# A change to a kernel

A Trainium2 kernel in raw Bass. Each change is traced through the code before it is run; then its result is given, and at the end why.

## The inputs

From the reference program:

~~~python
kernel_name = 'mk_conv_seq_d1_conv_nhwc768_r4_406329'
_drawn_inputs = setup_inputs
def setup_inputs(seed: int=0):
    np.random.seed(seed)
    _w = jnp.asarray
    def _rec_inputs():
        import jax
        import jax.numpy as jnp
        _gk = jax.random.key(seed)
        x = -0.0002221 + 1 * jax.random.normal(jax.random.fold_in(_gk, 1), (8, 16, 16, 192), jnp.float32)
        return x
    x = _rec_inputs()
    def _L0_conv_setup():
        import jax, jax.numpy as jnp
        import numpy as np
        B, H, W, C = (8, 16, 16, 192)
        HEADS = 12
        KD = C // HEADS
        WS = 14
        MLP_DIM = 768
        EPS = 1e-06
        def layer_norm(x, g, b):
            mu = jnp.mean(x, axis=-1, keepdims=True)
            var = jnp.var(x, axis=-1, keepdims=True)
            return (x - mu) * jax.lax.rsqrt(var + EPS) * g + b
        key = jax.random.key(seed)
        ks = jax.random.split(key, 10)
        s = 0.02
        return {'x': jax.random.normal(ks[0], (B, H, W, C), jnp.float32), 'ln1_g': jnp.ones((C,), jnp.float32), 'ln1_b': jnp.zeros((C,), jnp.float32), 'qkv_w': jax.random.normal(ks[1], (C, 3 * C), jnp.float32) * s, 'qkv_b': jnp.zeros((3 * C,), jnp.float32), 'proj_w': jax.random.normal(ks[2], (C, C), jnp.float32) * s, 'proj_b': jnp.zeros((C,), jnp.float32), 'rel_h': jax.random.normal(ks[3], (2 * WS - 1, KD), jnp.float32) * s, 'rel_w': jax.random.normal(ks[4], (2 * WS - 1, KD), jnp.float32) * s, 'ln2_g': jnp.ones((C,), jnp.float32), 'ln2_b': jnp.zeros((C,), jnp.float32), 'mlp_w1': jax.random.normal(ks[5], (C, MLP_DIM), jnp.float32) * s, 'mlp_b1': jnp.zeros((MLP_DIM,), jnp.float32), 'mlp_w2': jax.random.normal(ks[6], (MLP_DIM, C), jnp.float32) * s, 'mlp_b2': jnp.zeros((C,), jnp.float32)}
    _L0_conv_all = _L0_conv_setup()
    _L0_conv_in = {k: v for k, v in _L0_conv_all.items() if k in ('ln1_g', 'ln1_b', 'qkv_w', 'qkv_b', 'proj_w', 'proj_b', 'rel_h', 'rel_w', 'ln2_g', 'ln2_b', 'mlp_w1', 'mlp_b1', 'mlp_w2', 'mlp_b2')}
    del _L0_conv_all
    return {'x': x, 'L0_conv_ln1_g': _L0_conv_in['ln1_g'], 'L0_conv_ln1_b': _L0_conv_in['ln1_b'], 'L0_conv_qkv_w': _L0_conv_in['qkv_w'], 'L0_conv_qkv_b': _L0_conv_in['qkv_b'], 'L0_conv_proj_w': _L0_conv_in['proj_w'], 'L0_conv_proj_b': _L0_conv_in['proj_b'], 'L0_conv_rel_h': _L0_conv_in['rel_h'], 'L0_conv_rel_w': _L0_conv_in['rel_w'], 'L0_conv_ln2_g': _L0_conv_in['ln2_g'], 'L0_conv_ln2_b': _L0_conv_in['ln2_b'], 'L0_conv_mlp_w1': _L0_conv_in['mlp_w1'], 'L0_conv_mlp_b1': _L0_conv_in['mlp_b1'], 'L0_conv_mlp_w2': _L0_conv_in['mlp_w2'], 'L0_conv_mlp_b2': _L0_conv_in['mlp_b2']}
def setup_inputs(seed=0):
    import zlib
    import numpy as np
    out = dict(_drawn_inputs(seed))
    spreads = {'L0_conv_ln1_g': (1.0, 0.6),
     'L0_conv_ln1_b': (0.0, 0.8),
     'L0_conv_qkv_b': (0.0, 0.283),
     'L0_conv_proj_b': (0.0, 0.1),
     'L0_conv_ln2_g': (1.0, 0.6),
     'L0_conv_ln2_b': (0.0, 0.8),
     'L0_conv_mlp_b1': (0.0, 0.279),
     'L0_conv_mlp_b2': (0.0, 0.1)}
    factors = {'L0_conv_qkv_w': 6.735, 'L0_conv_rel_h': 8.0, 'L0_conv_rel_w': 8.0}
    for name, (base, spread) in spreads.items():
        noise = np.random.default_rng([zlib.crc32(name.encode()), seed]).standard_normal(out[name].shape)
        drawn = base * np.exp(spread * noise) if base else spread * noise
        out[name] = jnp.asarray(drawn.astype(out[name].dtype))
    for name, factor in factors.items():
        out[name] = (out[name] * factor).astype(out[name].dtype)
    return out
~~~

## The kernel

This version passes the check below. Parts that the changes do not touch are left out, as marked.

~~~python
from contextlib import ExitStack
import concourse.bass as bass
from concourse import mybir
F32 = mybir.dt.float32
F32R = mybir.dt.float32r
ACT = mybir.ActivationFunctionType
ALU = mybir.AluOpType
AX = mybir.AxisListType
B, H, W, C = 8, 16, 16, 192
HEADS = 12
KD = C // HEADS
WS = 14
MLP = 768
EPS = 1e-6
NIMG = H * W
T = B * NIMG
P = 128
NT = T // P
CHUNK = 512
NCH = T // CHUNK
WIN = WS * WS
HALF = WIN // 2
SIDE = WS * (W - WS)
REST = NIMG - WIN
MAIN = B * WIN
PAIR = 2 * REST
# ... lines 27 to 30 left out
R_MASK = R_BIAS + 4 * WS
R_MAX = R_MASK + 6
ROWS = R_MAX + 2
# ... lines 34 to 46 stand in the diff
    x_tiles = x.rearrange("b h w c -> (b h w) c").rearrange("(t p) c -> p t c", p=P)
    out_tiles = out.rearrange("b h w c -> (b h w) c").rearrange("(t p) c -> p t c", p=P)
    with ExitStack() as ctx:
        base = -(-nc.sbuf_base // 32) * 32
        def room(at, *tensors):
            placed = []
            for name, shape, *dt in tensors:
                placed.append(nc.alloc_sbuf_tensor_at(name, shape, dt[0] if dt else F32, offset=at))
                n = 4
                for k in shape[1:]:
                    n *= k
                at += -(-n // 32) * 32
            assert at <= nc.sbuf_usable_end, (at, nc.sbuf_usable_end)
            return at, placed
# ... lines 61 to 71 stand in the diff
        split, (hl0, hl1, hl2, bias8, bias4) = room(
            end, ("hl0", [P, 2, T]), ("hl1", [P, 2, KCOLS]), ("hl2", [P, 2, KCOLS]), ("bias8", [P, 2, 2, T]),
            ("bias4", [P, 2, T]))
# ... lines 75 to 85 stand in the diff
        _, (reld8, reld4) = room(split, ("reld8", [P, 2, 2 * WS - 1, A8]), ("reld4", [P, 2, 2 * WS - 1, HEADS - A8]))
        htw = (bias8[:, 0, 0], bias8[:, 1, 0])
# ... lines 88 to 95 stand in the diff
            "w_in", "rel_in", "rel_zero", "x0_in", "x1_in", "x2_in", "x3_in", "kst_in", "qst_in", "ops_const", "bs_ready", "v_ones",
            "var_ready", "std_ready", "rstd_ready", "xn_ready", "tp_done", "ht0_ready", "ht1_ready",
            "proj_done", "xf_ready", "hi_ready", "lo_ready", "bias_done", "bhi_ready", "blo_ready",
# ... lines 99 to 105 stand in the diff
        o_in = [s["o_in"], s["o_in1"]]
        const_in = [s["c0_in"], s["c1_in"], s["c2_in"]]
        x_in = [s["x0_in"], s["x1_in"], s["x2_in"], s["x3_in"]]
        G1A, B1A, G1B, B1B, G2A, B2A, G2B, B2B = range(8)
        BQKV = 8
        BM1 = 11
        SCL = 17
# ... lines 113 to 116 left out
        def bias_views(v):
            kind, b = v // 4, v % 4
            r0, r1 = (0, 112) if kind < 2 else (0, 56) if kind == 2 else (64, 120)
            bank = ps[r0:r1, 4 + v % 4, :].rearrange("p (j i t) -> p j i t", j=4, i=B)
# ... lines 121 to 132 left out
            if kind % 2 == 0:
                src = (bank[:, 0:n, :, 0:WS], bank[:, 0:n, :, WS:W], bank[:, 2:4])
# ... lines 135 to 141 stand in the diff
            def load_x(c):
                sp.dma_start(xt[:, c % 2], x_tiles[:, 4 * c:4 * c + 4, :]).then_inc(x_in[c], 16)
            load_x(0)
            sp.dma_start(ident[:], ident_in).then_inc(s["w_in"], 16)
            sp.dma_start(vec[:], vectors).then_inc(s["w_in"], 16)
# ... lines 147 to 165 left out
            def load_operands(h):
# ... lines 167 to 177 left out
                src = hl[tk][rk:rk + KD]
                sp.dma_start(k[0:2 * KD], src[:, 0:1].to_broadcast([KD, 2, KCOLS])).then_inc(sl, 16)
                sp.dma_start(k[2 * KD:R_BIAS], src[:, 1]).then_inc(sl, 16)
                if h == 0:
                    sp.wait_ge(s["bhi_ready"], 8)
                    sp.wait_ge(s["blo_ready"], 8)
                if h == A8:
                    sp.wait_ge(s["bhi_ready"], 16)
                    sp.wait_ge(s["blo_ready"], 16)
                for a_ in range(2):
                    if h < A8:
                        src = bias8[h:h + A8 * (WS - 1) + 1:A8, a_]
                    else:
# ... lines 191 to 207 stand in the diff
                sp.wait_ge(s["tp_done"], 2 * (c - 1))
# ... lines 209 to 211 left out
            load_operands(1)
# ... lines 213 to 237 stand in the diff
            sp.wait_ge(s["y_out"], 16 * (NT // 2))
        @block.gpsimd
        def _(pool):
            g = nc.gpsimd
            n_chain = [0]
            def after(ins):
                n_chain[0] += 1
                ins.then_inc(s["chain_pool"], 1)
                pool.wait_ge(s["chain_pool"], n_chain[0])
            def normalise(c):
                pool.wait_ge(x_in[c], 16)
                pool.wait_ge(s["rstd_ready"], c + 1)
                for k in range(4):
                    t = 4 * c + k
                    g.tensor_scalar(xt[:, c % 2, k], xt[:, c % 2, k], rstd[:, t:t + 1], nmr[:, t:t + 1],
                                    ALU.mult, ALU.add).then_inc(s["xn_ready"], 1)
# ... lines 254 to 276 left out
            def pads(m, n):
                b_ = bs[:, m:m + 1].to_broadcast([P, WIN])
                g.tensor_copy(hi[m][:, PADS:KCOLS].bitcast(F32R), b_).then_inc(s["pads_ready"], 1)
                pool.wait_ge(s["pads_ready"], 2 * n + 1)
                g.tensor_tensor(lo[m][:, PADS:KCOLS].bitcast(F32R), b_, hi[m][:, PADS:KCOLS],
                                ALU.subtract).then_inc(s["pads_ready"], 1)
# ... lines 283 to 295 stand in the diff
                    c = t // 4
                    pool.wait_ge(s["xn2_ready"], t + 1)
                    g.tensor_tensor(xres[:, 4 * c:4 * c + 4], xres[:, 4 * c:4 * c + 4],
                                    rb[:, 1:2].to_broadcast([P, 4, C]), ALU.add).then_inc(s["xb2_ready"], 1)
        @block.scalar
        def _(act):
# ... lines 302 to 305 left out
            def channels0(c):
                act.wait_ge(s["tp_done"], 2 * c + 1)
                a.activation(ht0[:, c * CHUNK:(c + 1) * CHUNK], ps[:, c % 2, :], ACT.Identity,
                             scale=vec[:, G1A:G1A + 1], bias=vec[:, B1A:B1A + 1]).then_inc(s["ht0_ready"], 1)
# ... lines 310 to 330 left out
            def shifts(h):
# ... lines 332 to 338 stand in the diff
                if h == 0 and gi == 0:
                    act.wait_ge(s["blo_ready"], 16)
                b0 = 2 + 2 * (n % 2)
                if gi < 4:
                    k = 4 * h + gi
                    if k >= 2:
                        act.wait_ge(s["pv_done"], 6 * ((k - 2) // 4) + (k - 2) % 4 + 1)
                    a.activation(pm[:, gi % 2], ps[0:HALF, b0:b0 + 2, 0:2 * WIN], ACT.Exp).then_inc(s["exp_done"], 1)
                elif gi == 4:
                    if h:
                        act.wait_ge(s["pv_done"], 6 * h)
# ... lines 350 to 381 stand in the diff
            n_chain = [0]
            def after(ins):
                n_chain[0] += 1
                ins.then_inc(s["chain_dve"], 1)
                dve.wait_ge(s["chain_dve"], n_chain[0])
# ... lines 387 to 393 left out
            def rstd_of(t0, t1):
                after(v_.reciprocal(rstd[:, t0:t1], std[:, t0:t1]))
                return v_.scalar_tensor_tensor(nmr[:, t0:t1], mv[:, t0:t1, 0], -1.0, rstd[:, t0:t1], ALU.mult, ALU.mult)
# ... lines 397 to 432 left out
                            v_.tensor_copy(o, i).then_inc(s["htw_ready"], 1)
# ... lines 434 to 455 left out
            for u in range(10):
                dve.wait_ge(s["v_done"], u + 1)
                n = HALF if u < 8 else PAIR
                src = ps[0:n, u % 4, 0:2 * C].rearrange("p (k h d) -> p k h d", k=2, h=HEADS)
                dst = v_main[:, 2 * u:2 * u + 2] if u < 8 else v_rest[:, 2 * (u - 8):2 * (u - 8) + 2]
# ... lines 461 to 464 left out
            for v in range(16):
                dve.wait_ge(s["bhi_ready"], v + 1)
                for src, high, low in bias_views(v):
# ... lines 468 to 484 stand in the diff
                n, p_ = nmax[:, h % 2], parts[:, h % 2]
                views = ((n[:, 0:2 * B], p_[:, 0:2 * B], p_[:, 2 * B:4 * B]),
# ... lines 487 to 492 left out
                o.then_inc(s["parts_ready"], 1)
            for h in range(HEADS):
# ... lines 495 to 564 stand in the diff
                pe.wait_ge(s["ht0_ready"], c + 1)
                pe.wait_ge(s["ht1_ready"], c + 1)
                for m in range(3):
# ... lines 568 to 570 left out
                    for k, (wt, ht) in enumerate(((wq0, ht0), (wq1, ht1))):
                        o = mm(ps[:, 4 + u % 4, :], wt[:, P * m:P * (m + 1)], ht[:, cols], start=(k == 0), stop=(k == 1))
                    o.then_inc(s["proj_done"], 1)
# ... lines 574 to 580 stand in the diff
            for u in range(10):
                if u < 4:
                    pe.wait_ge(s["ht0_ready"], NCH)
                    pe.wait_ge(s["ht1_ready"], NCH)
                if u == 0:
                    pe.wait_ge(s["htw_ready"], 2 * NCH + 4)
                if u >= 4:
                    pe.wait_ge(s["v_ready"], u - 3)
                for k in range(2):
                    n, c0 = (HALF, HALF * (2 * u + k)) if u < 8 else (PAIR, MAIN + PAIR * (2 * (u - 8) + k))
# ... lines 591 to 596 left out
            for v in range(16):
# ... lines 598 to 603 left out
                src = natural(xf0 if kind < 2 else xf2, 0, B)
                for j in range(4):
                    idx = 4 * b + j
                    shift0 = WS - 1 - idx % WS
                    r = src[:, :, idx, :] if kind in (0, 2) else src[:, :, :, idx]
                    o = mm(ps[part, 4 + v % 4, P * j:P * (j + 1)], table[:, shift0 * nh:(shift0 + WS) * nh], r,
# ... lines 610 to 625 stand in the diff
                        o = mm(ps[0:HALF, bank, WIN * t:WIN * (t + 1)],
                               q[0:R_MASK, WIN * n + HALF * t:WIN * n + HALF * (t + 1)],
                               kk[0:R_MASK, WIN * n:WIN * (n + 1)], start=True, stop=True)
                else:
                    c0 = MAIN + PAIR * (n - B)
                    mm(ps[0:PAIR, bank, 0:PAIR], q[0:R_MAX, c0:c0 + PAIR], kk[0:R_MAX, c0:c0 + PAIR], start=True, stop=True)
                    o = mm(ps[0:PAIR, bank, PAIR:PAIR + WIN], q[0:R_MAX, c0:c0 + PAIR], kk[0:R_MAX, PADS:KCOLS],
                           start=True, stop=True)
# ... lines 634 to 640 stand in the diff
                q, kk, b0 = qop[h % RING], kop[h % RING], 2 + 2 * (n % 2)
                if gi == 0:
                    pe.wait_ge(shift_in[h % 2], 32 * (h // 2 + 1))
                if n >= 2:
                    pe.wait_ge(s["exp_done"], n - 1)
                if h == 0 and gi < 2:
# ... lines 647 to 653 stand in the diff
                                   q[:, WIN * img:WIN * (img + 1)], start=True, stop=True)
# ... lines 655 to 658 left out
                else:
                    for p_ in range(NP):
                        c0 = MAIN + PAIR * p_
# ... lines 662 to 664 left out
            def sums(h, gi):
                pe.wait_ge(s["exp_done"], 6 * h + gi + 1)
                if gi == 0 and h:
                    pe.wait_ge(s["osb_ready"], 2 * h - 1)
                if gi == 4 and h:
                    pe.wait_ge(s["osb_ready"], 2 * h)
# ... lines 671 to 678 stand in the diff
                    for t in range(2):
                        for p_ in range(NP):
                            o = mm(ps[32 * p_:32 * p_ + VD, 7, 0:PAIR], v_pad[:, h, :],
                                   ppad[:, t, PAIR * p_:PAIR * (p_ + 1)], start=(t == 0), stop=False)
                else:
                    for p_ in range(NP):
# ... lines 685 to 744 stand in the diff
                    if u >= 2:
                        pe.wait_ge(s["y_ready"], u - 1)
# ... lines 747 to 758 stand in the diff
            second_layer(NCH - 1)
# ... lines 760 to 783 left out
    for n, (_, _, cls) in enumerate(cols[WIN:WIN + PAIR]):
        q[R_MASK + cls, 2 * WIN + n] = 1.0
    return k[R_BIAS:], q[R_MASK:]
def kernel(**inputs):
# ... lines 788 to 808 left out
    rows = np.zeros((3, C), np.float32)
# ... lines 810 to 823 stand in the diff
    args = {n: nc.dram_tensor(f"in_{n}", a.shape, _mybir.dt.from_np(a.dtype), kind="ExternalInput").ap()
# ... lines 825 to 829 left out
~~~

## The check

Each version is built for the chip and then run in the instruction-level simulator with its race detector on. The run must end, and the outputs must be finite and agree with the reference within bounds. A version can fail by a data race, a semaphore race, a deadlock, NaN or inf, wrong values, a read of memory that it has not written, or a refusal by the build. The simulator fills memory that was never written with NaN and refuses most reads of bytes that still belong to an earlier tile.

## Change 1, to the kernel above

~~~diff
--- before.py
+++ after.py
@@ -34,13 +34,15 @@
 MASKED = -1.0e30
 A8 = 8
 VD = KD + 1
-H0 = P // VD
-D0, D1 = VD * H0, VD * (HEADS - H0)
 QUAD = 2 * WIN + PAIR
 RING = 3
+LEAD = 7
 NMAX = 2 * (2 * B + NP)
 def natural(ap, img0, n):
     return ap[:, img0 * NIMG:(img0 + n) * NIMG].rearrange("p (i h w) -> p i h w", i=n, h=H)
+def images_of(group):
+    first = 4 * (group % 2) + group // 2
+    return first, first + 2
 def rest(ap):
     return ap[:, MAIN:T].rearrange("p (i t) -> p i t", i=B)
 def window_attention_block(nc, x, qkv_w, proj_w, mlp_w1, mlp_w2, vectors, rows, rel, kconst, qconst, selector, ident_in, out):
@@ -61,11 +63,11 @@
         def sem(name):
             return ctx.enter_context(nc.semaphore(name))
         ps = ctx.enter_context(nc.psum_tensor("ps", [P, 8, 512], F32))
-        end, (ident, vec, vbias, bs, stats, mv, var, std, rstd, nmr, nmax, parts, shift,
+        end, (ident, vec, vbias, bs, stats, mv, var, std, rstd, nmr, nmax, parts, shift, den,
               v_main, v_rest, v_pad, kst, qop0, qop1, kop0, kop1) = room(
             base, ("ident", [P, P]), ("vec", [P, 32]), ("vbias", [P, C]), ("bs", [P, 3]), ("stats", [P, NT, 6]),
             ("mv", [P, NT, 2]), ("var", [P, NT]), ("std", [P, NT]), ("rstd", [P, NT]), ("nmr", [P, NT]),
-            ("nmax", [PAIR, 2, NMAX // 2]), ("parts", [PAIR, 2, NMAX]), ("shift", [NMAX, 2, PAIR]),
+            ("nmax", [PAIR, 2, NMAX // 2]), ("parts", [PAIR, 2, NMAX]), ("shift", [NMAX, 2, PAIR]), ("den", [P, QUAD // 2]),
             ("v_main", [HALF, 2 * B, HEADS, VD]), ("v_rest", [PAIR, NP, HEADS, VD]),
             ("v_pad", [HALF, HEADS, VD]), ("kst", [ROWS, 512]), ("qop0", [ROWS, T], F32R), ("qop1", [ROWS, T], F32R),
             ("kop0", [ROWS, KCOLS], F32R), ("kop1", [ROWS, KCOLS], F32R))
@@ -75,11 +77,14 @@
         hl = (hl0, hl1, hl2)
         hi, lo = [a[:, 0] for a in hl], [a[:, 1] for a in hl]
         bias = (bias8[:, 0], bias8[:, 1], bias4)
-        late, (xres, xn2, h20, h21, gl, w10, w11, w2t, wp0, wp1, on0, rb, sel, rec) = room(
-            end, ("xres", [P, NT, C]), ("xn2", [P, NT, C]), ("h20", [P, T]), ("h21", [C - P, T]),
-            ("gl", [P, 2, 6, CHUNK]), ("w10", [P, MLP]), ("w11", [C - P, MLP]), ("w2t", [P, 6, C]), ("wp0", [D0, C]),
-            ("wp1", [D1, C]), ("on0", [P, T]), ("rb", [P, 2, C]), ("sel", [P, 2, P]), ("rec", [P, 2, 2, CHUNK]))
+        late, (xres, xn2, h2h, h2l, h2s, full0, full1, gl, w10, w10h, w10l, w11, w11s, w11l, w2t, wp0, wp1, on0, rb, sel) = room(
+            end, ("xres", [P, NT, C]), ("xn2", [P, NT, C]), ("h2h", [P, 2, CHUNK], F32R), ("h2l", [P, 2, CHUNK], F32R),
+            ("h2s", [P, 2, CHUNK], F32R), ("full0", [P, CHUNK]), ("full1", [C - P, CHUNK]),
+            ("gl", [P, 2, 6, CHUNK]), ("w10", [P, MLP]), ("w10h", [P, MLP], F32R), ("w10l", [P, MLP], F32R),
+            ("w11", [P, MLP]), ("w11s", [P, MLP], F32R), ("w11l", [C - P, MLP], F32R), ("w2t", [P, 6, C]),
+            ("wp0", [P, C]), ("wp1", [C - P, C]), ("on0", [P, T]), ("rb", [P, 2, C]), ("sel", [A8, P]))
         assert late <= split
+        gl_at = end + 2 * 4 * NT * C + 3 * 8 * CHUNK + 2 * 4 * CHUNK
         _, (xt, ht0, ht1, xf0, xf2, xf1, wq0, wq1, relc) = room(
             split, ("xt", [P, 2, 4, C]), ("ht0", [P, T]), ("ht1", [C - P, T]), ("xf0", [P, T]), ("xf2", [P, T]),
             ("xf1", [P, T]), ("wq0", [P, 3 * C]), ("wq1", [C - P, 3 * C]), ("relc", [P, 2, 2 * WS - 1]))
@@ -88,8 +93,9 @@
         _, (qop2, kop2, pm, ppad, prest, osb, ot0, ot1) = room(
             split, ("qop2", [ROWS, T], F32R), ("kop2", [ROWS, KCOLS], F32R), ("pm", [HALF, 2, 2, 2 * WIN]),
             ("ppad", [HALF, 2, B * REST]), ("prest", [PAIR, B * REST]), ("osb", [P, 2, QUAD]),
-            ("ot0", [P, T]), ("ot1", [P, T]))
-        _, (on1,) = room(split, ("on1", [P, T]))
+            ("ot0", [P, T]), ("ot1", [C - P, T]))
+        _, (on1,) = room(split, ("on1", [C - P, T]))
+        rd = nc.alloc_sbuf_tensor_at("rd", [A8, 2, T], F32, offset=gl_at)
         qop, kop = (qop0, qop1, qop2), (kop0, kop1, kop2)
         xf = (xf0, xf1, xf2)
         s = {n: sem(n) for n in (
@@ -99,7 +105,7 @@
             "v_done", "v_ready", "op_in", "op_in1", "op_in2", "s_done", "max_ready", "mt_done", "shift_ready", "shift_in", "shift_in1",
             "st_done", "exp_done", "pv_done", "osb_ready", "o_in", "o_in1", "psum_zero",
             "late_in", "rden_ready", "bc_done", "on_ready", "pr_done", "x2_ready", "st2_var", "st2_std", "st2_rstd", "xn2_ready",
-            "tp2_done", "h20_ready", "h21_ready", "m1_done", "gl_ready", "m2_done", "y_ready", "y_out", "chain_dve", "chain_pool", "xpb_ready", "parts_ready", "xb2_ready", "pads_ready", "c0_in", "c1_in", "c2_in", "reld_ready", "htw_ready",
+            "tp2_done", "h2h_ready", "h2l_ready", "w1_split", "m1_done", "gl_ready", "m2_done", "y_ready", "y_out", "chain_dve", "chain_pool", "xpb_ready", "parts_ready", "rd0_in", "rd1_in", "xb2_ready", "pads_ready", "c0_in", "c1_in", "c2_in", "reld_ready", "htw_ready",
         )}
         op_in = [s["op_in"], s["op_in1"], s["op_in2"]]
         shift_in = [s["shift_in"], s["shift_in1"]]
@@ -135,7 +141,14 @@
             else:
                 src = (bank[:, 0:n, :, 0:WS], bank[:, :, :, WS:H], bank[:, 2:4, :, 0:WS])
             return list(zip(src, places(0), places(1)))[:3 if b == 3 else 2]
+        def score_bank(h, n):
+            return (13 * h + n - (1 if 0 < h and n < 2 else 0)) % 2
+        def max_bank(h):
+            return (13 * h + (14 if h + 1 < HEADS else 12)) % 2
+        def spread_bank(k, j):
+            return (max_bank(HEADS - 1) + 1 + j) % 2
         N_OP = 6 * 16
+        N_LATE = 13 * 16
         block = ctx.enter_context(nc.Block())
         @block.sync
         def _(sp):
@@ -191,17 +204,13 @@
                         n, r0 = HEADS - A8, 64 * a_ + h - A8
                         src = bias4[r0:r0 + n * (WS - 1) + 1:n]
                     sp.dma_start(q[R_BIAS + 2 * WS * a_:R_BIAS + 2 * WS * (a_ + 1)], src).then_inc(sl, 16)
-            def load_shift(h):
-                q = qop[h % RING].bitcast(F32)[R_MAX:ROWS]
-                sp.wait_ge(s["shift_ready"], h + 1)
-                sp.dma_start(q[:, 0:MAIN], shift[0:4 * B, h % 2, 0:HALF]).then_inc(shift_in[h % 2], 16)
-                sp.dma_start(q[:, MAIN:T], shift[4 * B:NMAX, h % 2]).then_inc(shift_in[h % 2], 16)
             def store_heads_output(h):
                 sp.wait_ge(s["osb_ready"], 2 * (h + 1))
-                dst, r0 = (ot0, VD * h) if h < H0 else (ot1, VD * (h - H0))
+                sp.dma_start(den[8 * h:8 * (h + 1)], osb[KD:P:32, h % 2]).then_inc(o_in[h % 2], 16)
+                dst, r0 = (ot0, KD * h) if h < A8 else (ot1, KD * (h - A8))
                 for j in range(4):
-                    sp.dma_start(dst[r0:r0 + VD, QUAD * j:QUAD * (j + 1)],
-                                 osb[32 * j:32 * j + VD, h % 2]).then_inc(o_in[h % 2], 16)
+                    sp.dma_start(dst[r0:r0 + KD, QUAD * j:QUAD * (j + 1)],
+                                 osb[32 * j:32 * j + KD, h % 2]).then_inc(o_in[h % 2], 16)
             sp.wait_ge(s["kst_in"], 32)
             lay_constants(0)
             for c in range(2, NCH):
@@ -213,25 +222,28 @@
             sp.wait_ge(s["bhi_ready"], 16)
             sp.wait_ge(s["blo_ready"], 16)
             lay_constants(2)
-            load_shift(0)
             for h in range(HEADS):
                 if h + 2 < HEADS:
                     load_operands(h + 2)
-                if h + 1 < HEADS:
-                    load_shift(h + 1)
-                store_heads_output(h)
-                if h == HEADS - 2:
+                if h:
+                    store_heads_output(h - 1)
+                if h == HEADS - 3:
                     for r in range(RING):
                         sp.wait_ge(op_in[r], N_OP * (HEADS // RING))
+                    for dst, src in ((w10[:], mlp_w1[0:P]), (w11[0:C - P], mlp_w1[P:C]), (w11[C - P:P], mlp_w1[P:C]),
+                                     (sel[:], selector), (rb[:, 0], rows[1:2, :].to_broadcast([P, C])),
+                                     (rb[:, 1], rows[2:3, :].to_broadcast([P, C])),
+                                     (w2t[:], mlp_w2.rearrange("(m p) c -> p m c", p=P)),
+                                     (wp0[:], proj_w[0:P]), (wp1[:], proj_w[P:C])):
+                        sp.dma_start(dst, src).then_inc(s["late_in"], 16)
                     for t in range(0, NT, 4):
                         sp.dma_start(xres[:, t:t + 4], x_tiles[:, t:t + 4]).then_inc(s["late_in"], 16)
-                    for dst, src in ((w10[:], mlp_w1[0:P]), (w11[:], mlp_w1[P:C]),
-                                     (w2t[:], mlp_w2.rearrange("(m p) c -> p m c", p=P)),
-                                     (wp0[:], proj_w[0:D0]), (wp1[:], proj_w[D0:D0 + D1]),
-                                     (rb[:, 0], rows[1:2, :].to_broadcast([P, C])),
-                                     (rb[:, 1], rows[2:3, :].to_broadcast([P, C])),
-                                     (sel[:], selector)):
-                        sp.dma_start(dst, src).then_inc(s["late_in"], 16)
+                if h == HEADS - 1:
+                    sp.wait_ge(s["rden_ready"], 1)
+                    sp.dma_start(rd[:, 0], den[0:8 * A8]).then_inc(s["rd0_in"], 16)
+            store_heads_output(HEADS - 1)
+            sp.wait_ge(s["rden_ready"], 2)
+            sp.dma_start(rd[0:HEADS - A8, 1], den[8 * A8:8 * HEADS]).then_inc(s["rd1_in"], 16)
             for t in range(0, NT, 2):
                 sp.wait_ge(s["y_ready"], t // 2 + 1)
                 sp.dma_start(out_tiles[:, t:t + 2], xn2[:, t:t + 2]).then_inc(s["y_out"], 16)
@@ -283,13 +295,13 @@
             pads(1, 0)
             pads(2, 1)
             pool.wait_ge(s["pads_ready"], 4)
-            pool.wait_ge(s["late_in"], 12 * 16)
+            pool.wait_ge(s["late_in"], N_LATE)
             for c in range(NCH):
                 g.tensor_tensor(xres[:, 4 * c:4 * c + 4], xres[:, 4 * c:4 * c + 4],
                                 rb[:, 0:1].to_broadcast([P, 4, C]), ALU.add).then_inc(s["xpb_ready"], 1)
             for t in range(NT):
-                if t == 0:
-                    pool.wait_ge(s["st2_rstd"], 1)
+                if t % (NT // 2) == 0:
+                    pool.wait_ge(s["st2_rstd"], t // (NT // 2) + 1)
                 g.tensor_scalar(xn2[:, t], xres[:, t], rstd[:, t:t + 1], nmr[:, t:t + 1],
                                 ALU.mult, ALU.add).then_inc(s["xn2_ready"], 1)
                 if t % 4 == 3:
@@ -332,7 +344,11 @@
                 act.wait_ge(s["mt_done"], h + 1)
                 if h >= 2:
                     act.wait_ge(shift_in[h % 2], 32 * (h // 2))
-                a.copy(shift[:, h % 2].bitcast(F32R), ps[0:NMAX, 0, 0:PAIR]).then_inc(s["shift_ready"], 1)
+                a.copy(shift[:, h % 2].bitcast(F32R), ps[0:NMAX, max_bank(h), 0:PAIR]).then_inc(s["shift_ready"], 1)
+                act.wait_ge(s["shift_ready"], h + 1)
+                q = qop[h % RING].bitcast(F32)[R_MAX:ROWS]
+                act.dma_start(q[:, 0:MAIN], shift[0:4 * B, h % 2, 0:HALF]).then_inc(shift_in[h % 2], 16)
+                act.dma_start(q[:, MAIN:T], shift[4 * B:NMAX, h % 2]).then_inc(shift_in[h % 2], 16)
             def exp_group(h, gi):
                 n = 6 * h + gi
                 act.wait_ge(s["st_done"], n + 1)
@@ -350,32 +366,48 @@
                     a.activation(ppad[:], ps[0:HALF, b0:b0 + 2, 0:B * REST], ACT.Exp).then_inc(s["exp_done"], 1)
                 else:
                     a.activation(prest[:], ps[0:PAIR, b0, 0:B * REST], ACT.Exp).then_inc(s["exp_done"], 1)
-            def outputs(h):
+            def main_output(h):
                 if h >= 2:
-                    act.wait_ge(o_in[h % 2], 4 * 16 * (h // 2))
+                    act.wait_ge(o_in[h % 2], 5 * 16 * (h // 2))
+                act.wait_ge(s["pv_done"], 6 * h + 4)
+                a.copy(osb[:, h % 2, 0:2 * WIN], ps[:, 6, 0:2 * WIN]).then_inc(s["osb_ready"], 1)
+            def rest_output(h):
                 act.wait_ge(s["pv_done"], 6 * h + 6)
-                a.copy(osb[:, h % 2, 0:2 * WIN], ps[:, 6, 0:2 * WIN]).then_inc(s["osb_ready"], 1)
                 a.copy(osb[:, h % 2, 2 * WIN:QUAD], ps[:, 7, 0:PAIR]).then_inc(s["osb_ready"], 1)
             shifts(0)
             for h in range(HEADS):
                 for gi in range(6):
-                    if gi == 5 and h + 1 < HEADS:
+                    exp_group(h, gi)
+                    if gi == 0 and h:
+                        rest_output(h - 1)
+                    if gi == (13 - LEAD) // 2 and h + 1 < HEADS:
                         shifts(h + 1)
-                    exp_group(h, gi)
-                outputs(h)
-            act.wait_ge(s["st2_var"], 1)
-            a.activation(std[:], var[:], ACT.Sqrt).then_inc(s["st2_std"], 1)
+                main_output(h)
+            rest_output(HEADS - 1)
+            for k in range(2):
+                n = slice(NT // 2 * k, NT // 2 * (k + 1))
+                act.wait_ge(s["st2_var"], k + 1)
+                a.activation(std[:, n], var[:, n], ACT.Sqrt).then_inc(s["st2_std"], 1)
+            def second_channels(c):
+                if c >= 2:
+                    act.wait_ge(s["m1_done"], 6 * (c - 1))
+                act.wait_ge(s["tp2_done"], 2 * c + 1)
+                a.activation(h2h[:, c % 2], ps[:, 6 + c % 2, :], ACT.Identity,
+                             scale=vec[:, G2A:G2A + 1], bias=vec[:, B2A:B2A + 1]).then_inc(s["h2h_ready"], 1)
+                act.wait_ge(s["tp2_done"], 2 * c + 2)
+                a.activation(h2s[0:C - P, c % 2], ps[0:C - P, c % 2, :], ACT.Identity,
+                             scale=vec[0:C - P, G2B:G2B + 1], bias=vec[0:C - P, B2B:B2B + 1]).then_inc(s["h2h_ready"], 1)
+            second_channels(0)
             for c in range(NCH):
-                act.wait_ge(s["tp2_done"], 2 * c + 1)
-                a.activation(h20[:, c * CHUNK:(c + 1) * CHUNK], ps[:, c % 2, :], ACT.Identity,
-                             scale=vec[:, G2A:G2A + 1], bias=vec[:, B2A:B2A + 1]).then_inc(s["h20_ready"], 1)
                 for m in range(6):
                     n = 6 * c + m
                     act.wait_ge(s["m1_done"], n + 1)
                     if c >= 2 and m == 0:
                         act.wait_ge(s["m2_done"], 2 * (c - 1))
-                    a.activation(gl[:, c % 2, m], ps[:, 4 + n % 2, :], ACT.Gelu,
+                    a.activation(gl[:, c % 2, m], ps[:, 2 + n % 2, :], ACT.Gelu,
                                  bias=vec[:, BM1 + m:BM1 + m + 1]).then_inc(s["gl_ready"], 1)
+                    if m == 3 and c + 1 < NCH:
+                        second_channels(c + 1)
         @block.vector
         def _(dve):
             v_ = nc.vector
@@ -468,17 +500,17 @@
                     o = v_.tensor_tensor(low.bitcast(F32R), src, high, ALU.subtract)
                 o.then_inc(s["blo_ready"], 1)
             def maxima(h, n):
-                k = 12 * h + n
+                k, bank = 12 * h + n, score_bank(h, n)
                 dve.wait_ge(s["s_done"], k + 1)
                 if n == 0 and h >= 2:
                     dve.wait_ge(s["mt_done"], h - 1)
                 if n < B:
                     v_.tensor_reduce(nmax[0:HALF, h % 2, 2 * n:2 * n + 2],
-                                     ps[0:HALF, k % 2, 0:2 * WIN].rearrange("p (t k) -> p t k", t=2),
+                                     ps[0:HALF, bank, 0:2 * WIN].rearrange("p (t k) -> p t k", t=2),
                                      AX.X, ALU.max, negate=True).then_inc(s["max_ready"], 1)
                 else:
                     p_ = 2 * B + n - B
-                    v_.tensor_reduce(nmax[:, h % 2, p_:p_ + 1], ps[0:PAIR, k % 2, 0:PAIR + WIN],
+                    v_.tensor_reduce(nmax[:, h % 2, p_:p_ + 1], ps[0:PAIR, bank, 0:PAIR + WIN],
                                      AX.X, ALU.max, negate=True).then_inc(s["max_ready"], 1)
             def maxima_parts(h):
                 dve.wait_ge(s["max_ready"], 12 * (h + 1))
@@ -495,70 +527,98 @@
                 for n in range(12):
                     maxima(h, n)
                 maxima_parts(h)
+            dve.wait_ge(o_in[0], 5 * 16 * A8 // 2)
+            dve.wait_ge(o_in[1], 5 * 16 * A8 // 2)
+            v_.reciprocal(den[0:8 * A8], den[0:8 * A8]).then_inc(s["rden_ready"], 1)
+            dve.wait_ge(s["late_in"], N_LATE)
+            v_.tensor_copy(w10h[:], w10[:])
+            after(v_.tensor_copy(w11s[:], w11[:]))
+            v_.tensor_tensor(w10l[:], w10[:], w10h[:], ALU.subtract).then_inc(s["w1_split"], 1)
+            v_.tensor_tensor(w11l[:], w11[0:C - P], w11s[0:C - P], ALU.subtract).then_inc(s["w1_split"], 1)
             def tokens_of(ap, j):
-                n = natural(ap, 0, B)
-                return (n[:, j:j + 5:4, 0:WS, 0:WS], n[:, 2 * j:2 * j + 2, 0:WS, WS:W], n[:, 2 * j:2 * j + 2, WS:H, :])
+                n = natural(ap, 2 * j, 2)
+                return n[:, :, 0:WS, 0:WS], n[:, :, 0:WS, WS:W], n[:, :, WS:H, :]
             def in_quadrant(ap):
                 r = ap[:, 2 * WIN:QUAD].rearrange("p (i t) -> p i t", i=2)
                 return (ap[:, 0:2 * WIN].rearrange("p (i h w) -> p i h w", i=2, h=WS),
                         r[:, :, 0:SIDE].rearrange("p i (h w) -> p i h w", h=WS),
                         r[:, :, SIDE:REST].rearrange("p i (h w) -> p i h w", w=W))
-            for k in range(2):
-                dve.wait_ge(o_in[k], 4 * 16 * HEADS // 2)
+            def normalise(k, j):
+                dst, src, n = ((on0, ot0, P), (on1, ot1, C - P))[k]
+                dve.wait_ge(s["bc_done"], 4 * k + j + 1)
+                for d, x1, x2 in zip(tokens_of(dst[0:n], j), in_quadrant(src[0:n, QUAD * j:QUAD * (j + 1)]),
+                                     in_quadrant(ps[0:n, spread_bank(k, j), :])):
+                    o = v_.tensor_tensor(d, x1, x2, ALU.mult)
+                o.then_inc(s["on_ready"], 1)
             for j in range(4):
-                dve.wait_ge(s["bc_done"], j + 1)
-                for kc, n in ((0, D0), (1, D1)):
-                    o = v_.reciprocal(rec[0:n, j % 2, kc], ps[0:n, 2 * (j % 2) + kc, :])
+                normalise(0, j)
+            dve.wait_ge(o_in[0], 5 * 16 * HEADS // 2)
+            dve.wait_ge(o_in[1], 5 * 16 * HEADS // 2)
+            v_.reciprocal(den[8 * A8:8 * HEADS], den[8 * A8:8 * HEADS]).then_inc(s["rden_ready"], 1)
+            def residual(c):
+                for u in (2 * c, 2 * c + 1):
+                    dve.wait_ge(s["pr_done"], u + 1)
+                    dve.wait_ge(s["xpb_ready"], c + 1)
+                    v_.tensor_tensor(xres[:, 2 * u:2 * u + 2], ps[:, 2 + u % 4, 0:2 * C].rearrange("p (k c) -> p k c", k=2),
+                                     xres[:, 2 * u:2 * u + 2], ALU.add).then_inc(s["x2_ready"], 1)
+                for u in (2 * c, 2 * c + 1):
+                    dve.wait_ge(s["x2_ready"], u + 1)
+                    for t in (2 * u, 2 * u + 1):
+                        o = v_.bn_stats(stats[:, t], xres[:, t])
                 after(o)
-                for kc, (n, o_, src) in enumerate(((D0, on0, ot0), (D1, on1, ot1))):
-                    for d, x1, x2 in zip(tokens_of(o_[0:n], j), in_quadrant(src[0:n, QUAD * j:QUAD * (j + 1)]),
-                                         in_quadrant(rec[0:n, j % 2, kc])):
-                        o = v_.tensor_tensor(d, x1, x2, ALU.mult)
-                    o.then_inc(s["on_ready"], 1)
-            for u in range(NT // 2):
-                dve.wait_ge(s["pr_done"], u + 1)
-                dve.wait_ge(s["xpb_ready"], u // 2 + 1)
-                v_.tensor_tensor(xres[:, 2 * u:2 * u + 2], ps[:, 4 + u % 4, 0:2 * C].rearrange("p (k c) -> p k c", k=2),
-                                 xres[:, 2 * u:2 * u + 2], ALU.add).then_inc(s["x2_ready"], 1)
-                dve.wait_ge(s["x2_ready"], u + 1)
-                for t in (2 * u, 2 * u + 1):
-                    o = v_.bn_stats(stats[:, t], xres[:, t])
-            after(o)
-            for t in range(NT):
-                o = v_.bn_aggr(mv[:, t], stats[:, t])
-            after(o)
-            v_.tensor_scalar(var[:], mv[:, :, 1], EPS, None, ALU.add).then_inc(s["st2_var"], 1)
-            dve.wait_ge(s["st2_std"], 1)
-            rstd_of(0, NT).then_inc(s["st2_rstd"], 1)
-            def second_channels1(c):
-                dve.wait_ge(s["tp2_done"], 2 * c + 2)
-                v_.tensor_scalar(h21[:, c * CHUNK:(c + 1) * CHUNK], ps[0:64, 2 + c % 2, :], vec[0:64, G2B:G2B + 1],
-                                 vec[0:64, B2B:B2B + 1], ALU.mult, ALU.add).then_inc(s["h21_ready"], 1)
+                for t in range(4 * c, 4 * c + 4):
+                    o = v_.bn_aggr(mv[:, t], stats[:, t])
+                if c % 2:
+                    after(o)
+                    n = slice(4 * c - 4, 4 * c + 4)
+                    v_.tensor_scalar(var[:, n], mv[:, n, 1], EPS, None, ALU.add).then_inc(s["st2_var"], 1)
+            def second_rstd(k):
+                dve.wait_ge(s["st2_std"], k + 1)
+                rstd_of(NT // 2 * k, NT // 2 * (k + 1)).then_inc(s["st2_rstd"], 1)
+            normalise(1, 0)
+            normalise(1, 1)
+            residual(0)
+            normalise(1, 2)
+            residual(1)
+            normalise(1, 3)
+            second_rstd(0)
+            residual(2)
+            residual(3)
+            second_rstd(1)
+            def second_channels_lo(c):
+                dve.wait_ge(s["h2h_ready"], 2 * c + 2)
+                v_.tensor_scalar(full0[:], ps[:, 6 + c % 2, :], vec[:, G2A:G2A + 1], vec[:, B2A:B2A + 1], ALU.mult, ALU.add)
+                after(v_.tensor_scalar(full1[:], ps[0:C - P, c % 2, :], vec[0:C - P, G2B:G2B + 1],
+                                       vec[0:C - P, B2B:B2B + 1], ALU.mult, ALU.add))
+                if c >= 2:
+                    dve.wait_ge(s["m1_done"], 6 * (c - 1))
+                v_.tensor_tensor(h2l[:, c % 2], full0[:], h2h[:, c % 2], ALU.subtract).then_inc(s["h2l_ready"], 1)
+                v_.tensor_tensor(h2s[C - P:P, c % 2], full1[:], h2s[0:C - P, c % 2], ALU.subtract).then_inc(s["h2l_ready"], 1)
             def results(c):
                 for u in (2 * c, 2 * c + 1):
                     dve.wait_ge(s["m2_done"], u + 1)
                     dve.wait_ge(s["xb2_ready"], c + 1)
-                    v_.tensor_tensor(xn2[:, 2 * u:2 * u + 2], ps[:, 6 + u % 2, 0:2 * C].rearrange("p (k c) -> p k c", k=2),
+                    v_.tensor_tensor(xn2[:, 2 * u:2 * u + 2], ps[:, 4 + u % 2, 0:2 * C].rearrange("p (k c) -> p k c", k=2),
                                      xres[:, 2 * u:2 * u + 2], ALU.add).then_inc(s["y_ready"], 1)
-            second_channels1(0)
+            second_channels_lo(0)
             for c in range(NCH):
                 if c + 1 < NCH:
-                    second_channels1(c + 1)
+                    second_channels_lo(c + 1)
                 results(c)
         @block.tensor
         def _(pe):
             mm = nc.tensor.matmul
             pe.wait_ge(s["w_in"], 11 * 16)
-            def transposes(c, src, ready, done, evac0, evac1):
+            def transposes(c, src, ready, done, banks, evac, n):
                 pe.wait_ge(ready, 4 * (c + 1))
                 if c >= 2:
-                    pe.wait_ge(evac0, c - 1)
-                    pe.wait_ge(evac1, c - 1)
+                    for e in evac:
+                        pe.wait_ge(e, n * (c - 1))
                 for k in range(4):
-                    o = nc.tensor.transpose(ps[:, c % 2, P * k:P * (k + 1)], src(c, k)[:, 0:P], ident[:])
+                    o = nc.tensor.transpose(ps[:, banks[0] + c % 2, P * k:P * (k + 1)], src(c, k)[:, 0:P], ident[:])
                 o.then_inc(done, 1)
                 for k in range(4):
-                    o = nc.tensor.transpose(ps[0:64, 2 + c % 2, P * k:P * (k + 1)], src(c, k)[:, P:C], ident[:])
+                    o = nc.tensor.transpose(ps[0:64, banks[1] + c % 2, P * k:P * (k + 1)], src(c, k)[:, P:C], ident[:])
                 o.then_inc(done, 1)
             def project(c):
                 cols = slice(c * CHUNK, (c + 1) * CHUNK)
@@ -574,7 +634,7 @@
             def early_src(c, k):
                 return xt[:, c % 2, k]
             for c in range(NCH):
-                transposes(c, early_src, s["xn_ready"], s["tp_done"], s["ht0_ready"], s["ht1_ready"])
+                transposes(c, early_src, s["xn_ready"], s["tp_done"], (0, 2), (s["ht0_ready"], s["ht1_ready"]), 1)
                 if c:
                     project(c - 1)
             project(NCH - 1)
@@ -610,16 +670,18 @@
                            start=True, stop=True)
                 o.then_inc(s["bias_done"], 1)
             def score_piece(h, n):
-                k = 12 * h + n
-                q, kk, bank = qop[h % RING], kop[h % RING], k % 2
+                k, bank = 12 * h + n, score_bank(h, n)
+                q, kk = qop[h % RING], kop[h % RING]
                 if n == 0:
                     pe.wait_ge(op_in[h % RING], N_OP * (h // RING + 1))
                     pe.wait_ge(const_in[h % RING], 5 * 16)
                     if h == 0:
                         pe.wait_ge(s["v_ready"], 10)
-                    else:
-                        pe.wait_ge(s["shift_ready"], h)
-                if k >= 2:
+                if h and n == 2:
+                    pe.wait_ge(s["max_ready"], k)
+                elif h and n == 3:
+                    pe.wait_ge(s["shift_ready"], h)
+                elif k >= 2:
                     pe.wait_ge(s["max_ready"], k - 1)
                 if n < B:
                     for t in range(2):
@@ -634,7 +696,9 @@
                 o.then_inc(s["s_done"], 1)
             def max_rows(h):
                 pe.wait_ge(s["parts_ready"], h + 1)
-                nc.tensor.transpose(ps[0:NMAX, 0, 0:PAIR], parts[:, h % 2, :],
+                if h + 1 < HEADS:
+                    pe.wait_ge(s["max_ready"], 12 * (h + 1) + 1)
+                nc.tensor.transpose(ps[0:NMAX, max_bank(h), 0:PAIR], parts[:, h % 2, :],
                                     ident[0:PAIR, 0:PAIR]).then_inc(s["mt_done"], 1)
             def weights(h, gi):
                 n = 6 * h + gi
@@ -647,7 +711,7 @@
                     pe.wait_ge(s["blo_ready"], 16)
                 if gi < 4:
                     for i in range(2):
-                        img = 2 * gi + i
+                        img = images_of(gi)[i]
                         for t in range(2):
                             o = mm(ps[0:HALF, b0 + i, WIN * t:WIN * (t + 1)],
                                    kk[:, WIN * img + HALF * t:WIN * img + HALF * (t + 1)],
@@ -671,8 +735,8 @@
                 if gi < 4:
                     for t in range(2):
                         for i in range(2):
-                            img = 2 * gi + i
-                            r0, c0 = 32 * (img % 4), WIN * (img // 4)
+                            img = images_of(gi)[i]
+                            r0, c0 = 32 * (img // 2), WIN * (img % 2)
                             o = mm(ps[r0:r0 + VD, 6, c0:c0 + WIN], v_main[:, 2 * img + t, h, :],
                                    pm[:, gi % 2, i, WIN * t:WIN * (t + 1)], start=(t == 0), stop=(t == 1))
                 elif gi == 4:
@@ -685,60 +749,84 @@
                         o = mm(ps[32 * p_:32 * p_ + VD, 7, 0:PAIR], v_rest[:, p_, h, :],
                                prest[:, PAIR * p_:PAIR * (p_ + 1)], start=False, stop=True)
                 o.then_inc(s["pv_done"], 1)
-            plan = {0: (0, 1, 2), 1: (3, 4, 5), 2: (6, 7, 8, 9), 3: (10, 11)}
+            def spread(k, j):
+                n, heads = ((P, A8), (C - P, HEADS - A8))[k]
+                if j == 0:
+                    pe.wait_ge((s["rd0_in"], s["rd1_in"])[k], 16)
+                    pe.wait_ge(s["late_in"], N_LATE)
+                    pe.wait_ge(s["shift_ready"], HEADS)
+                if 4 * k + j >= 2:
+                    pe.wait_ge(s["on_ready"], 4 * k + j - 1)
+                mm(ps[0:n, spread_bank(k, j), :], sel[0:heads, 0:n], rd[0:heads, k, QUAD * j:QUAD * (j + 1)],
+                   start=True, stop=True).then_inc(s["bc_done"], 1)
+            def scores_for_maxima(g):
+                h, n = g // 12 + 1, g % 12
+                if h < HEADS:
+                    score_piece(h, n)
+                if n == 1 and h <= HEADS:
+                    max_rows(h - 1)
             for n in range(12):
                 score_piece(0, n)
-            max_rows(0)
+            for g in range(LEAD):
+                scores_for_maxima(g)
             for h in range(HEADS):
                 for gi in range(6):
+                    g = 12 * h + 2 * gi + LEAD
                     weights(h, gi)
-                    if h + 1 < HEADS:
-                        for n in plan.get(gi, ()):
-                            score_piece(h + 1, n)
-                        if gi == 4:
-                            max_rows(h + 1)
+                    scores_for_maxima(g)
                     if gi:
                         sums(h, gi - 1)
-                sums(h, 5)
-            for k in range(2):
-                pe.wait_ge(o_in[k], 4 * 16 * HEADS // 2)
-            pe.wait_ge(s["late_in"], 12 * 16)
-            pe.wait_ge(s["exp_done"], 6 * HEADS)
-            for j in range(4):
-                if j >= 2:
-                    pe.wait_ge(s["on_ready"], 2 * (j - 1))
-                for kc, (n, o_) in enumerate(((D0, ot0), (D1, ot1))):
-                    o = mm(ps[0:n, 2 * (j % 2) + kc, :], sel[0:n, kc, 0:n], o_[0:n, QUAD * j:QUAD * (j + 1)],
-                           start=True, stop=True)
-                o.then_inc(s["bc_done"], 1)
-            pe.wait_ge(s["on_ready"], 8)
-            pe.wait_ge(s["osb_ready"], 2 * HEADS)
-            for u in range(NT // 2):
-                if u >= 4:
-                    pe.wait_ge(s["x2_ready"], u - 3)
-                for k in range(2):
-                    t = 2 * u + k
-                    for kc, (o_, w_) in enumerate(((on0[0:D0], wp0), (on1[0:D1], wp1))):
-                        o = mm(ps[:, 4 + u % 4, C * k:C * (k + 1)], o_[:, P * t:P * (t + 1)], w_[:],
-                               start=(kc == 0), stop=(kc == 1))
-                o.then_inc(s["pr_done"], 1)
+                    elif h:
+                        sums(h - 1, 5)
+                    scores_for_maxima(g + 1)
+                    if h == HEADS - 1 and gi in (1, 2, 3, 4):
+                        spread(0, gi - 1)
+            sums(HEADS - 1, 5)
+            def projection(c):
+                for u in (2 * c, 2 * c + 1):
+                    if u == 0:
+                        pe.wait_ge(s["exp_done"], 6 * HEADS)
+                    if u >= 4:
+                        pe.wait_ge(s["x2_ready"], u - 3)
+                    pe.wait_ge(s["on_ready"], 4 + c + 1)
+                    for k in range(2):
+                        t = 2 * u + k
+                        for kc, (o_, w_) in enumerate(((on0, wp0), (on1, wp1))):
+                            o = mm(ps[:, 2 + u % 4, C * k:C * (k + 1)], o_[:, P * t:P * (t + 1)], w_[:],
+                                   start=(kc == 0), stop=(kc == 1))
+                    o.then_inc(s["pr_done"], 1)
+            spread(1, 0)
+            spread(1, 1)
+            projection(0)
+            spread(1, 2)
+            projection(1)
+            spread(1, 3)
+            projection(2)
+            projection(3)
             def late_src(c, k):
                 return xn2[:, 4 * c + k]
             def second_transposes(c):
-                transposes(c, late_src, s["xn2_ready"], s["tp2_done"], s["h20_ready"], s["h21_ready"])
-            second_transposes(0)
-            pe.wait_ge(s["x2_ready"], NT // 2)
+                if c == 0:
+                    pe.wait_ge(s["osb_ready"], 2 * HEADS)
+                    pe.wait_ge(s["on_ready"], 8)
+                transposes(c, late_src, s["xn2_ready"], s["tp2_done"], (6, 0), (s["h2h_ready"], s["h2l_ready"]), 2)
             def hidden(c):
-                pe.wait_ge(s["h20_ready"], c + 1)
-                pe.wait_ge(s["h21_ready"], c + 1)
+                pe.wait_ge(s["h2h_ready"], 2 * (c + 1))
+                pe.wait_ge(s["h2l_ready"], 2 * (c + 1))
                 for m in range(6):
                     n = 6 * c + m
+                    if n == 0:
+                        pe.wait_ge(s["w1_split"], 2)
+                        pe.wait_ge(s["x2_ready"], NT // 2)
                     if n >= 2:
                         pe.wait_ge(s["gl_ready"], n - 1)
-                    for kc, (wt, ht) in enumerate(((w10, h20), (w11, h21))):
-                        o = mm(ps[:, 4 + n % 2, :], wt[:, P * m:P * (m + 1)], ht[:, c * CHUNK:(c + 1) * CHUNK],
-                               start=(kc == 0), stop=(kc == 1))
+                    terms = ((w10h, h2h[:, c % 2]), (w10l, h2h[:, c % 2]), (w10h, h2l[:, c % 2]),
+                             (w11s, h2s[:, c % 2]), (w11l, h2s[0:C - P, c % 2]))
+                    for i, (wt, ht) in enumerate(terms):
+                        o = mm(ps[:, 2 + n % 2, :], wt[:, P * m:P * (m + 1)], ht, start=(i == 0), stop=(i == 4))
                     o.then_inc(s["m1_done"], 1)
+                    if m == 2 and c + 1 < NCH:
+                        second_transposes(c + 1)
             def second_layer(c):
                 pe.wait_ge(s["gl_ready"], 6 * (c + 1))
                 for u in (2 * c, 2 * c + 1):
@@ -747,12 +835,11 @@
                     for k in range(2):
                         t = 2 * (u % 2) + k
                         for m in range(6):
-                            o = mm(ps[:, 6 + u % 2, C * k:C * (k + 1)], gl[:, c % 2, m, P * t:P * (t + 1)], w2t[:, m],
+                            o = mm(ps[:, 4 + u % 2, C * k:C * (k + 1)], gl[:, c % 2, m, P * t:P * (t + 1)], w2t[:, m],
                                    start=(m == 0), stop=(m == 5))
                     o.then_inc(s["m2_done"], 1)
+            second_transposes(0)
             for c in range(NCH):
-                if c + 1 < NCH:
-                    second_transposes(c + 1)
                 hidden(c)
                 if c:
                     second_layer(c - 1)
@@ -810,14 +897,11 @@
     rows[0] = i["qkv_b"][2 * C:]
     rows[1] = i["proj_b"]
     rows[2] = i["mlp_b2"]
-    proj = np.zeros((HEADS, VD, C), np.float32)
-    proj[:, :KD] = i["proj_w"].reshape(HEADS, KD, C)
-    selector = np.zeros((P, 2, P), np.float32)
-    for h in range(HEADS):
-        r = VD * (h % H0)
-        selector[r + KD, h // H0, r:r + VD] = 1.0
+    selector = np.zeros((A8, P), np.float32)
+    for h in range(A8):
+        selector[h, KD * h:KD * (h + 1)] = 1.0
     rel = np.ascontiguousarray(np.stack([i["rel_h"][::-1].T, i["rel_w"][::-1].T], axis=1))
-    arrays = {"x": i["x"], "qkv_w": i["qkv_w"], "proj_w": proj.reshape(D0 + D1, C), "selector": selector, "mlp_w1": i["mlp_w1"], "mlp_w2": i["mlp_w2"],
+    arrays = {"x": i["x"], "qkv_w": i["qkv_w"], "proj_w": i["proj_w"], "selector": selector, "mlp_w1": i["mlp_w1"], "mlp_w2": i["mlp_w2"],
               "vectors": vectors, "rows": rows, "rel": rel, "kconst": kconst, "qconst": qconst,
               "ident_in": np.eye(P, dtype=np.float32)}
     nc = _bacc.Bacc("TRN2", target_bir_lowering=False, num_devices=1)
~~~

### Trace

1. Hunks in order.
 - Constants: H0/D0/D1 go; `LEAD = 7` and `images_of` come.
 - SBUF: `den` is added; the late region is rebuilt (h2h/h2l/h2s, full0/1, split w1, `sel` [8,128]); `rd` is laid over `gl`; ot1/on1 shrink to 64 partitions.
 - Semaphores: rd0_in, rd1_in, h2h/h2l_ready and w1_split.
 - Banks: `score_bank`, `max_bank` and `spread_bank` replace k%2, the fixed bank 0 and `2 * (j % 2) + kc`.
 - SP: stores lag one head and add a `den` row DMA; late loads move to h=9; rd loads are new.
 - Pool: N_LATE, and st2_rstd in halves.
 - ACT: issues the shift DMAs, splits the outputs, adds `second_channels`.
 - DVE: reciprocals on `den`, split weights, `normalise`, `residual`, `second_channels_lo`.
 - PE: interleaved scores, `spread`, projection, five-term hidden, banks 6/7, 0/1, 2/3, 4/5.
 - Host: selector and proj_w.

2. Space. `rd` offset: 2·4·NT·C covers xres and xn2, 3·8·CHUNK covers h2h/h2l/h2s, and 2·4·CHUNK covers full0/full1, so `gl_at` is exactly `gl`. rd needs 16384 of gl's 24576 bytes. Late sum: 24576 + 12288 + 4096 + 24576 + 18432 + 4608 + 1536 + 8192 + 1536 + 512 = 100352. With KCOLS = T + WIN = 2244 the hl/bias room is 16384 + 35904 + 32768 + 16384 = 101440, so `assert late <= split` holds by 1088.

3. Total space. The base room sums to about 58240 with den's 1024, so split is near 159680. The largest printed room above it is xt…relc, 51936, giving 211616 plus base. Against 208 KiB = 212992 that leaves 1376 before `nc.sbuf_base`, whose value and `sbuf_usable_end` are not printed. The Trainium skill's SBUF page gives about 208 KiB usable. It fits for a small base; this stays a residual doubt.

4. Score banks. Head 0 alternates and ends n=11 in bank 1. Head 1: n0→12%2=0, n1→1, max_bank(0)=0, n2→15%2=1, n3→0, n11→0. Head 2: n0→1, n1→0, max(1)→1, n2→0. Strict alternation holds. Reuse waits: n=2 follows n1, `max_ready >= k` covers it; n=3 follows the transpose, `shift_ready >= h` covers the ACT copy; the others take k-1. The transpose follows n0, and `12 * (h + 1) + 1` covers that read. Head 11: n10→1, n11→0, max→1; parts_ready covers n10.

5. Can PE and ACT lock? score_piece(h+2,3) is g=12h+15, at gi=4 of head h, and needs shifts(h+1). ACT issues that after exp(h,3), waiting for mt_done h+2, from max_rows(h+1) at g=12h+13, gi=3. That precedes it on PE. max_rows(h+1) needs DVE's piece 0 of head h+2, g=12h+12, earlier still. The lead g=0..6 needs shifts(0), which precedes ACT's loop. No cycle.

6. Sums and outputs. PE places sums(h-1,5) after weights(h,0); ACT does rest_output(h-1) after exp(h,0). osb_ready runs main(0)=1, rest(0)=2, main(1)=3. sums(h,0) needs 2h-1 = main(h-1), sums(h,4) needs 2h = rest(h-1): banks 6 and 7 respectively. main_output waits `5 * 16 * (h // 2)`, five DMAs per head, so osb is free; SP issues store(h-2) in iteration h-1. Head 10 even needs 400, from heads 0,2,4,6,8. Fine.

7. PSUM bits in bank 6. images_of gives (0,2),(4,6),(1,3),(5,7); r0=32·(img//2), c0=WIN·(img%2). Interleaved groups sit in different quadrants, and images 1,3 start only after 0,2 finished. The PSUM page says the clear is per bank × quadrant and touches bits, not data, so column 0 survives. Quadrant j now holds images 2j and 2j+1 in both main and rest, matching `natural(ap, 2 * j, 2)`.

8. Shift DMA from ACT. It waits `shift_ready >= h+1` before issue, so the copy has landed. It writes rows R_MAX:ROWS of qop[h%3]; old readers weights(h-3) precede max_rows(h) on PE, and the PE page says matmuls complete in order. Concurrent score reads stop at R_MAX. weights(h,0) waits shift_in. Closed.

9. Denominators. osb[16,48,80,112] × 512 goes to eight rows of 256, same element order; the passing load_operands and shift DMAs also reshape this way. rd row h gets den rows 8h..8h+7. o_in at 5·16·8//2 = 320 is heads 0,2,4,6 or 1,3,5,7. Could head 8's increments fill it early? main_output(8) waits for 320 first, so no. The second reciprocal starts at partition 64 for 32 rows, after 480.

10. Late overlay. SP waits op_in for 384 on all rings in iteration 9, after load_operands(11) was issued, so hl and bias are done. Count: 9 + 4 = 13 = N_LATE. rd follows on SP. gl's first write follows m1_done, after every spread.

11. Spread. max_bank(11)=1, so spread_bank = j%2; bank 1 needs `shift_ready >= HEADS`, waited. rd0_in at h=11 gi=1 depends on store(10), hence rest_output(10), hence sums(10,5), issued at gi=0. Reuse: `on_ready >= 4k+j-1` names the spread two before. normalise(0) reads ot0, heads 0–7 only; normalise(1) follows the 480 waits. on1 over qop2 is written after bc_done 5, behind weights(11) on PE.

12. Projection and residual. Chunk c needs on_ready 5+c, from normalise(1,c). PE order s0 s1 p0 s2 p1 s3 p2 p3 against DVE n0 n1 r0 n2 r1 n3 rstd r2 r3: p2 needs on_ready 7 and x2_ready 1; p3 needs 8. No cycle. Banks 2–5 wait exp_done 72. Statistics halves: slice 0:8 at c=1, 8:16 at c=3; each has its Sqrt and rstd before Pool's t=0 and t=8.

13. MLP. Transposes use 6+c%2 and c%2, first after osb_ready 24 and on_ready 8; c≥2 waits both counters at 2(c-1), which include DVE's reads. DVE waits h2h_ready 2c+2, so ACT and DVE never share a bank for one chunk. h2h reuse waits m1_done 6(c-1). hidden(0) waits x2_ready 8 for banks 2–5. hidden(2) needs lo(2), which sits behind results(0) on DVE; second_layer(0) precedes hidden(2) on PE. ACT's second_channels(c+1) at m=3 follows transposes issued at m=2.

14. Values and operands. Terms are wh·hh + wl·hh + wh·hl for 128 rows; w11s holds the high weights twice, times hi and lo stacked, plus w11l·hi: only lo·lo is dropped. The DVE write to h2s[64:128] reads two inputs both starting at partition 0, so the quadrant rule is met. `after` on the second op covers the first on the in-order engine. selector rows 16h match ot and the unpadded proj_w.

15. Weighing. No ordering or value fault was found. The riskiest new access is rd over old hl and bias bytes, closed by `sp.wait_ge(op_in[r], N_OP * (HEADS // RING))`. The remaining doubt is the 1 KiB of growth near the SBUF limit. The forecast is a pass.

Verdict before the run: it passes the check (chance of passing: 80 in 100).

### Result

The version passed the check.

## Why change 1 passed

A near version failed with a data race:

~~~text
PsumBankConflict: PSUM bank conflict (core 0): DVE READ(ps) and the earlier Activation READ(ps) both use PSUM bank 6, partitions 0-31, and nothing orders them: the earlier instruction is Activation instruction #191 and engine DVE is only synchronized with Activation instructions through #190.
Prior Instruction I-887 : ACT Activation wait:S[tp2_done]>=1 out=[dt.float32r@h2h_78_set:[[1024, 128], [1, 512]]] in=[dt.float32@ps_set+3072:[[4096, 128], [1, 512]], dt.float32@vec_50_set+5:[[32, 128], [1, 1]], dt.float32@vec_50_set+4:[[32, 128], [1, 1]], 0] func=ActivationFunctionType.Identity  update:S[h2h_ready]++1
[cut]
~~~

From that version to this one:

~~~diff
--- before.py
+++ after.py
@@ -587,9 +587,8 @@
             second_rstd(1)
             def second_channels_lo(c):
-                dve.wait_ge(s["tp2_done"], 2 * c + 2)
+                dve.wait_ge(s["h2h_ready"], 2 * c + 2)
                 v_.tensor_scalar(full0[:], ps[:, 6 + c % 2, :], vec[:, G2A:G2A + 1], vec[:, B2A:B2A + 1], ALU.mult, ALU.add)
                 after(v_.tensor_scalar(full1[:], ps[0:C - P, c % 2, :], vec[0:C - P, G2B:G2B + 1],
                                        vec[0:C - P, B2B:B2B + 1], ALU.mult, ALU.add))
-                dve.wait_ge(s["h2h_ready"], 2 * c + 2)
                 if c >= 2:
                     dve.wait_ge(s["m1_done"], 6 * (c - 1))
~~~

The near version broke at the second layer norm's hand-over. For each chunk the Scalar and Vector engines both read the transposed tiles: bank `6 + c % 2`, and bank `c % 2`. The line that keeps them apart is `dve.wait_ge(s["h2h_ready"], 2 * c + 2)`, placed before both PSUM reads in `second_channels_lo`. For chunk 0 it demands 2, which is reached only after the two activations of `second_channels(0)` have finished.

The near version put `dve.wait_ge(s["tp2_done"], 2 * c + 2)` there and the `h2h_ready` wait after the reads. That orders Vector behind the transposes only. Its message names I-887, the Activation waiting `S[tp2_done]>=1` on `ps_set+3072`, which is bank 6, against a Vector read synchronised only through Activation #190. The Vector read is likely the one into `full0` for chunk 0, since the message does not print it.

The rule comes from the message and from the Trainium skill's PSUM page: two engines must not be in one bank and quadrant together, and a read against a read counts.

In the other direction, `transposes(..., (6, 0), (s["h2h_ready"], s["h2l_ready"]), 2)` waits for both readers before a bank is refilled.

On a chip. No chip run of this version is shown, and a pass in the simulator leaves that open.

The trace in hindsight. The forecast was right. Step 13 decided it: it quoted the `h2h_ready` wait of 2c+2 and drew from it that the two engines never share a bank for one chunk, which is exactly what the near version lost.

Step 12 is false in "p2 needs on_ready 7 and x2_ready 1": u=4 waits 1, but u=5 waits 2. Both come from `residual(0)`, so the absence of a cycle stands. Step 14 is false in "selector rows 16h": the code sets row `h`, columns 16h to 16h+15.

Steps 2 and 3 took KCOLS as T + WIN, whose definition is left out. The pass settles step 3's open doubt: the build accepted the space.

To carry over. When a change gives a second engine its own read of a PSUM bank, check that its wait covers the first engine's read and not just the producer's write, and that the wait stands before the read.
